# Pacing of the indirect scatter and gather DMAs on GpSimd in the FFN stage, with a small idle instruction after each one

A Trainium2 kernel in raw Bass, reviewed for correctness before it was run.

## The reference

~~~python
import numpy as np
import jax
import jax.numpy as jnp
def _softmax(x, axis=-1):
    return jax.nn.softmax(x, axis=axis)
def _gelu(x):
    return jax.nn.gelu(x, approximate=True)
def _silu(x):
    return jax.nn.silu(x)
def _sigmoid(x):
    return jax.nn.sigmoid(x)
def _layernorm(x, axis=-1, eps=1e-05):
    m = jnp.mean(x, axis=axis, keepdims=True)
    v = jnp.var(x, axis=axis, keepdims=True)
    return (x - m) / jnp.sqrt(v + eps)
def _scatter_add(tgt, idx, src, axis=0):
    return tgt.at[idx].add(src)
def _segment_sum(src, seg, n):
    return jax.ops.segment_sum(src, seg, n)
kernel_name = 'mk_macaron_d1_jaxref_r4_f7536b'
def setup_inputs(seed: int=0):
    np.random.seed(seed)
    _w = jnp.asarray
    def _L0_attn_setup():
        import jax, jax.numpy as jnp
        import numpy as np
        D_MODEL = 256
        D_STATE = 64
        D_HEAD = 64
        N_HEADS = 16
        D_INNER = D_HEAD * N_HEADS
        K = 4
        BATCH = 4
        SEQ = 1024
        LN_EPS = 1e-05
        def _ssd_scan(xh, Bm, Cm, A_param):
            A_disc = jnp.exp(-jnp.exp(A_param))
            def step(h, inp):
                x_t, B_t, C_t = inp
                h = h * A_disc + B_t[:, None, None, :] * x_t[..., None]
                y_t = jnp.einsum('bhdn,bn->bhd', h, C_t)
                return (h, y_t)
            b = xh.shape[0]
            h0 = jnp.zeros((b, N_HEADS, D_HEAD, D_STATE), xh.dtype)
            xs = (jnp.swapaxes(xh, 0, 1), jnp.swapaxes(Bm, 0, 1), jnp.swapaxes(Cm, 0, 1))
            _, ys = jax.lax.scan(step, h0, xs)
            return jnp.swapaxes(ys, 0, 1)
        key = jax.random.key(seed)
        k0, k1, k2, k3, k4 = jax.random.split(key, 5)
        x = jax.random.normal(k0, (BATCH, SEQ, D_MODEL), jnp.float32)
        in_proj_w = jax.random.normal(k1, (2 * D_INNER + 2 * D_STATE, D_MODEL), jnp.float32) / np.sqrt(D_MODEL).astype(np.float32)
        conv_w = jax.random.normal(k2, (D_INNER, 1, K), jnp.float32) * 0.5
        conv_b = jax.random.normal(k3, (D_INNER,), jnp.float32) * 0.1
        A_param = jnp.broadcast_to(-jnp.log(jnp.arange(1, D_STATE + 1, dtype=jnp.float32))[None, None, :], (N_HEADS, D_HEAD, D_STATE))
        ln_w = jnp.ones((D_INNER,), jnp.float32)
        ln_b = jnp.zeros((D_INNER,), jnp.float32)
        out_proj_w = jax.random.normal(k4, (D_MODEL, D_INNER), jnp.float32) / np.sqrt(D_INNER).astype(np.float32)
        return {'x': x, 'in_proj_w': in_proj_w, 'conv_w': conv_w, 'conv_b': conv_b, 'A_param': A_param, 'ln_w': ln_w, 'ln_b': ln_b, 'out_proj_w': out_proj_w}
    _L0_attn_in = _L0_attn_setup()
    def _L0_ffn_setup():
        import jax, jax.numpy as jnp
        import numpy as np
        B, S, H = (1, 512, 256)
        E, K = (16, 4)
        G, TG = (4, 2)
        I_MOE = 128
        N_SH = 2
        SCALE = 2.5
        def _mlp(x, gw, uw, dw):
            return jax.nn.silu(x @ gw.T) * (x @ uw.T) @ dw.T
        def _route(x2d, router_weight, e_bias):
            T = x2d.shape[0]
            scores = jax.nn.sigmoid(x2d @ router_weight.T)
            sc = scores + e_bias[None, :]
            group_scores = jnp.sum(jax.lax.top_k(sc.reshape(T, G, E // G), 2)[0], axis=-1)
            _, gidx = jax.lax.top_k(group_scores, TG)
            gmask = jnp.zeros((T, G), sc.dtype).at[jnp.arange(T)[:, None], gidx].set(1.0)
            smask = jnp.repeat(gmask, E // G, axis=1)
            masked = jnp.where(smask > 0, sc, 0.0)
            _, tidx = jax.lax.top_k(masked, K)
            tw = jnp.take_along_axis(scores, tidx, axis=1)
            tw = tw / (jnp.sum(tw, axis=-1, keepdims=True) + 1e-20)
            tw = tw * SCALE
            return (tidx, tw)
        def _moe_forward(hidden_states, router_weight, e_bias, gate_w, up_w, down_w, sh_gate_w, sh_up_w, sh_down_w):
            orig_shape = hidden_states.shape
            x = hidden_states.reshape(-1, H)
            T = x.shape[0]
            tidx, tw = _route(x, router_weight, e_bias)
            g = jnp.einsum('th,eih->tei', x, gate_w)
            u = jnp.einsum('th,eih->tei', x, up_w)
            h = jax.nn.silu(g) * u
            yo = jnp.einsum('tei,ehi->teh', h, down_w)
            combine = jnp.zeros((T, E), tw.dtype).at[jnp.arange(T)[:, None], tidx].add(tw)
            routed = jnp.einsum('te,teh->th', combine, yo)
            shared = _mlp(hidden_states.reshape(-1, H), sh_gate_w, sh_up_w, sh_down_w)
            return (routed + shared).reshape(orig_shape)
        key = jax.random.key(seed)
        ks = jax.random.split(key, 9)
        s = 0.02
        return {'hidden_states': jax.random.normal(ks[0], (B, S, H), jnp.float32), 'router_weight': jax.random.normal(ks[1], (E, H), jnp.float32) * s, 'e_bias': jnp.zeros((E,), jnp.float32), 'gate_w': jax.random.normal(ks[2], (E, I_MOE, H), jnp.float32) * s, 'up_w': jax.random.normal(ks[3], (E, I_MOE, H), jnp.float32) * s, 'down_w': jax.random.normal(ks[4], (E, H, I_MOE), jnp.float32) * s, 'sh_gate_w': jax.random.normal(ks[5], (N_SH * I_MOE, H), jnp.float32) * s, 'sh_up_w': jax.random.normal(ks[6], (N_SH * I_MOE, H), jnp.float32) * s, 'sh_down_w': jax.random.normal(ks[7], (H, N_SH * I_MOE), jnp.float32) * s}
    _L0_ffn_in = _L0_ffn_setup()
    _d = {'L0_attn_x': _L0_attn_in['x'], 'L0_attn_in_proj_w': _L0_attn_in['in_proj_w'], 'L0_attn_conv_w': _L0_attn_in['conv_w'], 'L0_attn_conv_b': _L0_attn_in['conv_b'], 'L0_attn_A_param': _L0_attn_in['A_param'], 'L0_attn_ln_w': _L0_attn_in['ln_w'], 'L0_attn_ln_b': _L0_attn_in['ln_b'], 'L0_attn_out_proj_w': _L0_attn_in['out_proj_w'], 'L0_ffn_router_weight': _L0_ffn_in['router_weight'], 'L0_ffn_e_bias': _L0_ffn_in['e_bias'], 'L0_ffn_gate_w': _L0_ffn_in['gate_w'], 'L0_ffn_up_w': _L0_ffn_in['up_w'], 'L0_ffn_down_w': _L0_ffn_in['down_w'], 'L0_ffn_sh_gate_w': _L0_ffn_in['sh_gate_w'], 'L0_ffn_sh_up_w': _L0_ffn_in['sh_up_w'], 'L0_ffn_sh_down_w': _L0_ffn_in['sh_down_w']}
    _x0 = _d['L0_attn_x']
    _d['L0_attn_x'] = jax.random.normal(jax.random.fold_in(jax.random.key(seed), 1), (4, 1024, 256), dtype=_x0.dtype)
    del _x0
    return _d
def reference(L0_attn_x, L0_attn_in_proj_w, L0_attn_conv_w, L0_attn_conv_b, L0_attn_A_param, L0_attn_ln_w, L0_attn_ln_b, L0_attn_out_proj_w, L0_ffn_router_weight, L0_ffn_e_bias, L0_ffn_gate_w, L0_ffn_up_w, L0_ffn_down_w, L0_ffn_sh_gate_w, L0_ffn_sh_up_w, L0_ffn_sh_down_w):
    def _L0_attn_ref(x, in_proj_w, conv_w, conv_b, A_param, ln_w, ln_b, out_proj_w):
        import jax, jax.numpy as jnp
        import numpy as np
        D_MODEL = 256
        D_STATE = 64
        D_HEAD = 64
        N_HEADS = 16
        D_INNER = D_HEAD * N_HEADS
        K = 4
        BATCH = 4
        SEQ = 1024
        LN_EPS = 1e-05
        def _ssd_scan(xh, Bm, Cm, A_param):
            A_disc = jnp.exp(-jnp.exp(A_param))
            def step(h, inp):
                x_t, B_t, C_t = inp
                h = h * A_disc + B_t[:, None, None, :] * x_t[..., None]
                y_t = jnp.einsum('bhdn,bn->bhd', h, C_t)
                return (h, y_t)
            b = xh.shape[0]
            h0 = jnp.zeros((b, N_HEADS, D_HEAD, D_STATE), xh.dtype)
            xs = (jnp.swapaxes(xh, 0, 1), jnp.swapaxes(Bm, 0, 1), jnp.swapaxes(Cm, 0, 1))
            _, ys = jax.lax.scan(step, h0, xs)
            return jnp.swapaxes(ys, 0, 1)
        b, L, _ = x.shape
        xBC = x @ in_proj_w.T
        xc = xBC[..., :D_INNER]
        z = xBC[..., D_INNER:2 * D_INNER]
        Bm = xBC[..., 2 * D_INNER:2 * D_INNER + D_STATE]
        Cm = xBC[..., 2 * D_INNER + D_STATE:]
        xt = jnp.swapaxes(xc, 1, 2)
        y = jax.lax.conv_general_dilated(xt, conv_w, window_strides=(1,), padding=[(K - 1, 0)], feature_group_count=D_INNER, dimension_numbers=('NCH', 'OIH', 'NCH'))
        xc = jnp.swapaxes(y + conv_b[None, :, None], 1, 2)
        xc = jax.nn.silu(xc)
        xh = xc.reshape(b, L, N_HEADS, D_HEAD)
        yssd = _ssd_scan(xh, Bm, Cm, A_param).reshape(b, L, D_INNER)
        yg = yssd * jax.nn.silu(z)
        mu = yg.mean(-1, keepdims=True)
        var = yg.var(-1, keepdims=True)
        yn = (yg - mu) / jnp.sqrt(var + LN_EPS) * ln_w + ln_b
        return yn @ out_proj_w.T
    def _L0_ffn_ref(hidden_states, router_weight, e_bias, gate_w, up_w, down_w, sh_gate_w, sh_up_w, sh_down_w):
        import jax, jax.numpy as jnp
        import numpy as np
        B, S, H = (1, 512, 256)
        E, K = (16, 4)
        G, TG = (4, 2)
        I_MOE = 128
        N_SH = 2
        SCALE = 2.5
        def _mlp(x, gw, uw, dw):
            return jax.nn.silu(x @ gw.T) * (x @ uw.T) @ dw.T
        def _route(x2d, router_weight, e_bias):
            T = x2d.shape[0]
            scores = jax.nn.sigmoid(x2d @ router_weight.T)
            sc = scores + e_bias[None, :]
            group_scores = jnp.sum(jax.lax.top_k(sc.reshape(T, G, E // G), 2)[0], axis=-1)
            _, gidx = jax.lax.top_k(group_scores, TG)
            gmask = jnp.zeros((T, G), sc.dtype).at[jnp.arange(T)[:, None], gidx].set(1.0)
            smask = jnp.repeat(gmask, E // G, axis=1)
            masked = jnp.where(smask > 0, sc, 0.0)
            _, tidx = jax.lax.top_k(masked, K)
            tw = jnp.take_along_axis(scores, tidx, axis=1)
            tw = tw / (jnp.sum(tw, axis=-1, keepdims=True) + 1e-20)
            tw = tw * SCALE
            return (tidx, tw)
        def _moe_forward(hidden_states, router_weight, e_bias, gate_w, up_w, down_w, sh_gate_w, sh_up_w, sh_down_w):
            orig_shape = hidden_states.shape
            x = hidden_states.reshape(-1, H)
            T = x.shape[0]
            tidx, tw = _route(x, router_weight, e_bias)
            g = jnp.einsum('th,eih->tei', x, gate_w)
            u = jnp.einsum('th,eih->tei', x, up_w)
            h = jax.nn.silu(g) * u
            yo = jnp.einsum('tei,ehi->teh', h, down_w)
            combine = jnp.zeros((T, E), tw.dtype).at[jnp.arange(T)[:, None], tidx].add(tw)
            routed = jnp.einsum('te,teh->th', combine, yo)
            shared = _mlp(hidden_states.reshape(-1, H), sh_gate_w, sh_up_w, sh_down_w)
            return (routed + shared).reshape(orig_shape)
        return _moe_forward(hidden_states, router_weight, e_bias, gate_w, up_w, down_w, sh_gate_w, sh_up_w, sh_down_w)
    x = L0_attn_x
    x = x + 0.5 * _L0_ffn_ref(_layernorm(x, axis=-1), L0_ffn_router_weight, L0_ffn_e_bias, L0_ffn_gate_w, L0_ffn_up_w, L0_ffn_down_w, L0_ffn_sh_gate_w, L0_ffn_sh_up_w, L0_ffn_sh_down_w)
    x = x + _L0_attn_ref(_layernorm(x, axis=-1), L0_attn_in_proj_w, L0_attn_conv_w, L0_attn_conv_b, L0_attn_A_param, L0_attn_ln_w, L0_attn_ln_b, L0_attn_out_proj_w)
    x = x + 0.5 * _L0_ffn_ref(_layernorm(x, axis=-1), L0_ffn_router_weight, L0_ffn_e_bias, L0_ffn_gate_w, L0_ffn_up_w, L0_ffn_down_w, L0_ffn_sh_gate_w, L0_ffn_sh_up_w, L0_ffn_sh_down_w)
    return x
_drawn_inputs = setup_inputs
def setup_inputs(seed=0):
    import zlib
    import numpy as np
    out = dict(_drawn_inputs(seed))
    spreads = {'L0_attn_ln_w': (1.0, 0.2), 'L0_attn_ln_b': (0.0, 0.1), 'L0_ffn_e_bias': (0.0, 0.52)}
    factors = {'L0_ffn_router_weight': 8.0,
     'L0_ffn_gate_w': 4.041,
     'L0_ffn_up_w': 4.003,
     'L0_ffn_down_w': 4.011,
     'L0_ffn_sh_gate_w': 3.55,
     'L0_ffn_sh_up_w': 3.536,
     'L0_ffn_sh_down_w': 3.525}
    for name, (base, spread) in spreads.items():
        noise = np.random.default_rng([zlib.crc32(name.encode()), seed]).standard_normal(out[name].shape)
        drawn = base * np.exp(spread * noise) if base else spread * noise
        out[name] = jnp.asarray(drawn.astype(out[name].dtype))
    for name, factor in factors.items():
        out[name] = (out[name] * factor).astype(out[name].dtype)
    return out
~~~

## The kernel before

This version passed the check below.

Parts that the change does not touch are left out, as marked.

~~~python
from contextlib import ExitStack
from dataclasses import dataclass, field
import math
import concourse.bass as bass
from concourse import mybir
P = 128
D = 256
KT = D // P
TOK = 4096
TILE = 512
SUB = TILE // P
NT = TOK // TILE
E = 16
SH = 2
NU = SH + E
GROUPS = 4
EPG = E // GROUPS
NB = TOK // P
GT = (3, 3, 2)
NG = len(GT)
TILE0 = [sum(GT[0:g]) for g in range(NG)]
GB = [SUB * n for n in GT]
GMAX = max(GB)
NP = NB // 2
PAIR0 = [2 * t for t in TILE0]
PAD = E * (P - 1)
BLOCKS = [sum(GB[0:g + 1]) for g in range(NG)]
TILES = -(-((4 * TOK + PAD + (E - 4) * (P - 1)) // P) // 4) * 4
READY = [(4 * P * n - PAD) // P // 4 * 4 for n in BLOCKS[0:-1]] + [TILES]
USED = [-(-((4 * P * n + PAD) // P) // 4) * 4 for n in BLOCKS[0:-1]] + [TILES]
TILE_AT = [0] + READY[0:-1]
RP = [(b - a) // 2 for a, b in zip(TILE_AT, READY)]
XQ = 4
YO = 4
GBUF = 4
REST_SCATTER = (0, 0, 0)
REST_GATHER = (0, 0, 0)
PIECES_W = [(0, SH), (SH, SH + 6), (SH + 6, SH + 11), (SH + 11, NU)]
FIRST_NORMALIZE = {("route", 5): 3, ("both", 6): 4, ("both", 8): 5, ("shared", 2): 6, ("shared", 3): 7}
SECOND_NORMALIZE = {("route", 1): 2, ("shared", 2): 3, ("both", 6): 4, ("both", 8): 5, ("route", 10): 6, ("shared", 4): 7}
HEAD = 7
START = HEAD - 1
AHEAD = 2
TURN_H = 2
DOWN_ROUTED = 4
DOWN_SHARED = 3
COMBINE = 4
DIRECT = 3
PER = 6
WORDS = [(2 * n + PER - 1) // PER for n in RP]
LOGITS = ((0, 0), (1, 0), (0, 2 * P))
ROUND = 12582912.0
SENTINEL = -3.0e38
TAKEN = -2.0e38
LN_EPS = 1e-5
DI = 1024
CT = DI // P
NST = 64
HALF = P // 2
TAPS = 4
BATCH = 4
PAIRS = DI // 2
COL_Z, COL_BC, COL_CB = DI, 2 * DI, 2 * DI + P
NCOL = 2 * DI + 2 * P
MAX_RATE = 1.25
F32 = mybir.dt.float32
F32R = mybir.dt.float32r
U32 = mybir.dt.uint32
I32 = mybir.dt.int32
ALU = mybir.AluOpType
ACT = mybir.ActivationFunctionType
AX = mybir.AxisListType
def pairs_of_tiles(eng, body):
    for par in range(2):
        body(par, par)
    with eng.Fori(1, NT // 2 - 1) as i:
        for par in range(2):
            body(i * 2 + par, par)
    for par in range(2):
        body(NT - 2 + par, par)
def more(t, ahead):
    return not isinstance(t, int) or t + ahead < NT
def ffn_events(fresh):
    for r in range(0, 6):
        yield "route", r
    for r in range(0, 2 if fresh else 4):
        yield "shared", r
    for r in range(6, 10):
        yield "both", r
    for r in range(10, 12):
        yield "route", r
    if fresh:
        for r in range(2, 4):
            yield "shared", r
    else:
        yield "shared", 4
    for r in range(12, 16):
        yield "route", r
    if fresh:
        yield "shared", 4
    yield "shared", 5
    if fresh:
        for r in (10, 11):
            yield "shared", r
    for g in range(NG):
        for i in range(RP[g]):
            yield "routed", (g, i)
        if g == 0 and not fresh:
            for r in (10, 11):
                yield "shared", r
    for r in (12, 13, 14, 15):
        yield "shared", r
UNITS_OF = {"route": 0, "both": SH, "shared": SH, "routed": 1}
@dataclass
class Slot:
    event: int
    first: bool
    last: bool
    unit: int | None = None
    turns: list = field(default_factory=list)
    turn_h: int | None = None
    down: int | None = None
class Slots:
    def __init__(self, events):
        self.events = events
        self.slots, self.first, self.of_unit, self.units, self.of_output = [], {}, [], [], []
        outputs = [(kind, n) for kind, n in events if kind != "route"]
        for k in range(START, len(events)):
            kind, n = events[k]
            self.first[k] = len(self.slots)
            for u in range(max(1, UNITS_OF[kind])):
                slot = Slot(k, u == 0, u + 1 >= UNITS_OF[kind])
                if UNITS_OF[kind]:
                    slot.unit = len(self.units)
                    self.units.append((kind, n, u))
                    self.of_unit.append(len(self.slots))
                self.slots.append(slot)
        self.count = len(self.slots)
        for k in range(START + 1, len(events)):
            self.slots[self.turned_in(k)].turns.append(k)
        done = [s for s in self.slots if s.unit is not None and s.last]
        for yy, slot in enumerate(done):
            routed = self.units[slot.unit][0] == "routed"
            if routed:
                self.slots[self.of_unit[slot.unit] + TURN_H].turn_h = slot.unit
            at = self.of_unit[slot.unit] + (DOWN_ROUTED if routed else DOWN_SHARED)
            if at >= self.count:
                at = len(self.slots)
                self.slots.append(Slot(len(events), False, False))
            self.slots[at].down = yy
            self.of_output.append(slot.unit)
    def turned_in(self, k):
        return max(self.first[k] - AHEAD, 0)
    def routed_before(self, j):
        return sum(kind == "routed" for kind, _, _ in self.units[0:j])
    def of_pair(self, n):
        return [self.of_unit[j] for j, (kind, _, _) in enumerate(self.units) if kind == "routed"][n]
    def combine(self, g, b):
        return self.of_pair(USED[g] // 2 - 1) + DOWN_ROUTED + COMBINE + 8 * b // 5
    def stored_ahead_of(self, g, b):
        late = [n for n in range(sum(RP)) if self.of_pair(n) + DOWN_ROUTED >= self.combine(g, b) + 1]
        return late[0] if late else sum(RP)
class Places:
    def __init__(self, nc, label, base):
        self.nc, self.label, self.end, self.of = nc, label, base, {}
    def put(self, name, shape, dt=F32, at=None):
        start = self.end if at is None else at
        size = (math.prod(shape[1:]) * 4 + 31) // 32 * 32
        if at is None:
            self.end += size
        self.of[name] = start
        return self.nc.alloc_sbuf_tensor_at(f"{self.label}_{name}", shape, dt, offset=start)
def ffn_stage(nc, whole, consts, label, base, banks, src, dst, scratch, w, shared_sems, nth, spots=None):
    ident, upper, ones_m = consts["ident"], consts["upper"], consts["ones"]
    places = Places(nc, label, base)
    def sb(name, shape, dt=F32):
        return places.put(name, shape, dt, spots and spots[name])
    def sem(name):
        if name not in shared_sems:
            shared_sems[name] = whole.enter_context(nc.semaphore(f"ffn_{name}"))
        return shared_sems[name]
    def sems(name, n):
        return [sem(f"{name}{i}") for i in range(n)]
    xT_ps, gu_ps, hT_ps, y_ps = banks
    fresh = nth == 0
    xT_bank = [xT_ps[:, 0], xT_ps[:, 1]] if fresh else [hT_ps[:, 0], xT_ps[:, 1]]
    hT_bank = [hT_ps[:, 0], hT_ps[:, 1]] if fresh else [hT_ps[:, 1], xT_ps[:, 0]]
    LAST = tuple(("shared", r) for r in (12, 13, 14, 15))
    EVENTS = list(ffn_events(fresh))
    OUTPUTS = [(kind, n) for kind, n in EVENTS if kind != "route"]
    def turned(k):
        return xT_bank[k % 2 if fresh or k >= HEAD else 0]
    wgu = sb("wgu", [P, E, KT, 2 * P])
    wd = sb("wd", [P, E, D])
    xq = sb("xq", [P, XQ, SUB, D])
    yo = sb("yo", [P, YO, TILE])
    xn = sb("xn", [P, NB, D])
    xin = sb("xin", [P, NT, SUB, D])
    gbuf = sb("gbuf", [P, GBUF, 4, D])
    xT = sb("xT", [P, 2, TILE])
    sg = sb("sg", [P, 2, 2 * P])
    h = sb("h", [P, 2, 2 * P])
    hT = sb("hT", [P, 4, 2 * P])
    wgu_sh = sb("wgu_sh", [P, SH, KT, 2 * P])
    wd_sh = sb("wd_sh", [P, SH, D])
    blank = gbuf[:, 0]
    score_of = [sb("score0", [P, GMAX * E]), sb("score1", [P, GMAX * E])]
    sc_of = sb("sc", [P, GMAX * E])
    pmax_of = sb("pmax", [P, GMAX * GROUPS * 2])
    pmin_of = sb("pmin", [P, GMAX * GROUPS * 2])
    top1_of = sb("top1", [P, GMAX * GROUPS])
    mid1_of = sb("mid1", [P, GMAX * GROUPS])
    mid2_of = sb("mid2", [P, GMAX * GROUPS])
    gsum_of = sb("gsum", [P, GMAX * GROUPS])
    grank_of = sb("grank", [P, GMAX * GROUPS])
    beats_of = sb("beats", [P, GMAX * GROUPS])
    gmask_of = sb("gmask", [P, GMAX * GROUPS], U32)
    seek_of = sb("seek", [P, GMAX * (E + 4)])
    found_of = sb("found", [P, GMAX * (E + 4)])
    top8_of = sb("top8", [P, GMAX * 8])
    mask_of = sb("mask", [P, GMAX * E])
    wt_of = sb("wt", [P, GMAX * E])
    tsum_of = sb("tsum", [P, GMAX])
    counts_of = sb("counts", [P, 2 * GMAX * E])
    tot_of = sb("tot", [P, GMAX * E])
    run_of = sb("run", [P, GMAX * E])
    s8_of = sb("s8", [P, GMAX * 8])
    si_of = sb("si", [P, 3 * GMAX * 4], I32)
    wr = sb("wr", [P, KT, E])
    bias = sb("bias", [P, E])
    later = sb("later", [P, GROUPS])
    half_neg = sb("half_neg", [P, SUB])
    idle = sb("idle", [P, 2 * NB])
    bn = sb("bn", [P, SUB, 6])
    mv = sb("mv", [P, NT, SUB, 2])
    var = sb("var", [P, NT, SUB])
    rstd = sb("rstd", [P, NT, SUB])
    nbias = sb("nbias", [P, NT, SUB])
    bounds = sb("bounds", [P, NG * 2 * E])
    sign = sb("sign", [P, NG * 2 * E])
    sizes = sb("sizes", [P, 2 * E])
    starts = sb("starts", [P, 2 * E])
    open_at, open_end, space, rest_of, limit, jump, leap = (sb(n, [P, E]) for n in
                                                            "open_at open_end space rest_of limit jump leap".split())
    seg_long, seg_short = sb("seg_long", [P, E, GB[0]]), sb("seg_short", [P, E, GB[2]])
    seg = [seg_long, seg_long, seg_short]
    rows = [sb(f"rows{g}", [P, GB[g], 4], U32) for g in range(NG)]
    w4 = [sb(f"w4_{g}", [P, GB[g], 4]) for g in range(NG)]
    e_of = sb("e_of", [P, 1])
    words = [sb(f"words{g}", [1, WORDS[g]], I32) for g in range(NG)]
    small_in = sem("small_in")
    w_in = sems("w_in", len(PIECES_W))
    init_done = sem("init_done")
    filled = sems("filled", NG)
    x_in = sems("x_in", NT)
    q_in = sems("q_in", XQ)
    var_ready = sem("var_ready")
    rstd_ready = sem("rstd_ready")
    nbias_ready = sem("nbias_ready")
    xn_ready = sem("xn_ready")
    xT_in_psum = sem("xT_in_psum")
    xT_ready = sem("xT_ready")
    logits_in_psum = sem("logits_in_psum")
    score_ready = sem("score_ready")
    mask_ready = sem("mask_ready")
    counts_in_psum = sem("counts_in_psum")
    counts_copied = sem("counts_copied")
    rows_ready = sem("rows_ready")
    weights_ready = sem("weights_ready")
    e_ready = sem("e_ready")
    words_in_psum = sem("words_in_psum")
    words_ready = sem("words_ready")
    scattered = sems("scattered", NG)
    slot_done = sem("slot_done")
    silu_done = sem("silu_done")
    gated = sem("gated")
    hT_copied = sem("hT_copied")
    part_out = sem("part_out")
    y_out = sem("y_out")
    yo_stored = sems("yo_stored", YO)
    gathered = sems("gathered", GBUF)
    combined = sem("combined")
    stored = sems("stored", NT)
    chain = sem("chain")
    xg, yg = scratch["xg"], scratch["yg"]
    src_v = src.rearrange("(t p s) d -> t p s d", p=P, s=SUB)
    dst_v = dst.rearrange("(t p s) d -> t p s d", p=P, s=SUB)
    xg_v, yg_v = (a.rearrange("(q p s) d -> q p s d", p=P, s=SUB) for a in (xg, yg))
    at_event = {e: k for k, e in enumerate(EVENTS)}
    FILL = [0] + [n // 4 for n in USED]
    FINAL = [("shared", 14), ("shared", 15)]
    ROUTES = [(k, n) for k, (kind, n) in enumerate(EVENTS) if kind in ("route", "both")]
    COUNT_AT = [("shared", 0) if fresh else ("route", 5), ("route", 15), ("routed", (0, 5))]
    PACK_AT = [("both", 6) if fresh else ("shared", 3), ("shared", 5) if fresh else ("routed", (0, 1)), ("routed", (0, 11))]
    shifted = DIRECT if fresh else 0
    def group_of_pair(r):
        return max(g for g in range(NG) if PAIR0[g] <= r)
    def routed_before(g):
        return sum(RP[0:g])
    def routed_pair(n):
        g = max(g for g in range(NG) if routed_before(g) <= n)
        return g, n - routed_before(g)
    def outputs_before(kinds, yy):
        return sum(kind in kinds for kind, _ in OUTPUTS[0:yy])
    SLOTS = Slots(EVENTS)
    UNITS = SLOTS.units
    def after_event(k):
        return START if k < START else k + 1
    def sync(sp, other):
        def load_weights(piece):
            a, b = PIECES_W[piece]
            to_gu, to_d = (wgu_sh, wd_sh) if piece == 0 else (wgu[:, a - SH:b - SH], wd[:, a - SH:b - SH])
            sp.dma_start(to_gu.rearrange("p n k c -> p n (k c)"), w["gate_up"][:, a:b, :]).then_inc(w_in[piece], 16)
            sp.dma_start(to_d[:], w["down"][:, a:b, :]).then_inc(w_in[piece], 16)
        def fill(g):
            for q in range(FILL[g], FILL[g + 1]):
                sp.dma_start(xg_v[q], blank).then_inc(filled[g], 16)
        def load_quad(load):
            for g in range(NG):
                if 2 * load == routed_before(g):
                    sp.wait_ge(scattered[g], 16 * 4 * GB[g] * (nth + 1))
            if load >= XQ:
                sp.wait_ge(slot_done, SLOTS.turned_in(at_event["routed", routed_pair(2 * (load - XQ) + 1)]) + 1)
            sp.dma_start(xq[:, load % XQ], xg_v[load]).then_inc(q_in[load % XQ], 16)
        def store_y(n):
            sp.wait_ge(y_out, n + 1)
            sp.dma_start(yg_v[n // 2][:, 2 * (n % 2):2 * (n % 2) + 2, :],
                         yo[:, n % YO, :].rearrange("p (s d) -> p s d", s=2)).then_inc(yo_stored[n % YO], 16)
        def store_tile(t):
            sp.wait_ge(combined, SUB * (t + 1))
            sp.dma_start(dst_v[t], xin[:, t]).then_inc(stored[t], 16)
        sp.dma_start(wr[:], w["router"]).then_inc(small_in, 16)
        sp.dma_start(bias[:], w["e_bias"].partition_broadcast(P)).then_inc(small_in, 16)
        def load_tiles(ts):
            for t in ts:
                sp.dma_start(xin[:, t], src_v[t]).then_inc(x_in[t], 16)
        if fresh:
            load_tiles(range(NT))
            load_weights(0)
        else:
            load_tiles(range(4))
            load_weights(0)
            yield
            load_tiles(range(4, NT - 1))
            yield
            load_tiles((NT - 1,))
        next(other, None)
        if fresh:
            sp.wait_ge(init_done, 5)
            fill(0)
        for piece in range(1, len(PIECES_W)):
            load_weights(piece)
        if fresh:
            fill(1)
            fill(2)
        pairs = sum(RP)
        early = (DOWN_ROUTED + AHEAD) // 2
        for q in range(XQ + early):
            load_quad(q)
        ahead = [SLOTS.stored_ahead_of(group_of_pair(2 * t), SUB * (t + 1) - 1 - 2 * PAIR0[group_of_pair(2 * t)])
                 for t in range(TILE0[NG - 1])]
        for n in range(pairs):
            store_y(n)
            if n % 2 == 0 and XQ + early + n // 2 < pairs // 2:
                load_quad(XQ + early + n // 2)
            for t in range(TILE0[NG - 1]):
                if ahead[t] == n:
                    store_tile(t)
            if n == pairs - 16:
                next(other, None)
        next(other, None)
        for t in range(NT):
            if t >= TILE0[NG - 1] or ahead[t] == pairs:
                store_tile(t)
        for t in range(NT):
            sp.wait_ge(stored[t], 16)
    def gpsimd(pool, other):
        G = nc.gpsimd
        pool.wait_ge(consts["ready"], consts["count"])
        G.memset(half_neg[:], -0.5).then_inc(init_done, 1)
        G.memset(seg_long[:], 1.0).then_inc(init_done, 1)
        G.memset(seg_short[:], 1.0).then_inc(init_done, 1)
        G.memset(sign[:], 1.0).then_inc(init_done, 1)
        pool.wait_ge(init_done, 4)
        if fresh:
            G.memset(blank, 0.0).then_inc(init_done, 1)
        G.memset(seg_long[:, :, 0:1], 0.0).then_inc(init_done, 1)
        G.memset(seg_short[:, :, 0:1], 0.0).then_inc(init_done, 1)
        G.memset(sign[:, E - 1::E], 1.0 - E).then_inc(init_done, 1)
        pool.wait_ge(init_done, 7 + fresh)
        yield
        def rstd_of(t):
            pool.wait_ge(var_ready, t + 1)
            G.tensor_tensor(rstd[:, t], var[:, t], half_neg[:], ALU.pow).then_inc(rstd_ready, 1)
        rests = [0]
        def rest():
            G.tensor_tensor(idle[:, rests[0]:rests[0] + 1], ones_m[:, 0:1], half_neg[:, 0:1], ALU.pow)
            rests[0] += 1
        def scatter(g, b):
            if REST_SCATTER[g] and b and b % REST_SCATTER[g] == 0:
                rest()
            for k in range(4):
                G.indirect_dma_start(xg[0:USED[g] * P, :], bass.IndirectOffsetOnAxis(ap=rows[g][:, b, k:k + 1], axis=0),
                                     xn[:, SUB * TILE0[g] + b, :], None, bounds_check=USED[g] * P - 1,
                                     oob_is_err=False).then_inc(scattered[g], 16)
        def scatter_group(g):
            pool.wait_ge(rows_ready, g + 1)
            if fresh:
                pool.wait_ge(filled[g], 16 * (FILL[g + 1] - FILL[g]))
            for b in range(GB[g]):
                scatter(g, b)
                if fresh and g == 0 and b < 4:
                    rstd_of(4 + b)
                if not fresh and g == 0 and b in (1, 2, 4, 6):
                    rstd_of({1: 4, 2: 5, 4: 6, 6: 7}[b])
        def gather_group(g):
            upto = USED[g] // 2
            for s in range(YO):
                pool.wait_ge(yo_stored[s], 16 * len(range(s, upto, YO)))
            for b in range(GB[g]):
                n = SUB * TILE0[g] + b
                if n >= GBUF:
                    pool.wait_ge(combined, n - GBUF + 1)
                if REST_GATHER[g] and b and b % REST_GATHER[g] == 0:
                    rest()
                for k in range(4):
                    G.indirect_dma_start(gbuf[:, n % GBUF, k, :], None, yg[0:USED[g] * P, :],
                                         bass.IndirectOffsetOnAxis(ap=rows[g][:, b, k:k + 1], axis=0),
                                         bounds_check=USED[g] * P - 1,
                                         oob_is_err=False).then_inc(gathered[n % GBUF], 16)
                if g == NG - 1 and b in (2, 3, 4):
                    next(other, None)
        if fresh:
            for t in range(4):
                rstd_of(t)
        else:
            for t in range(4):
                rstd_of(t)
                yield
        next(other, None)
        scatter_group(0)
        next(other, None)
        scatter_group(1)
        scatter_group(2)
        next(other, None)
        gather_group(0)
        gather_group(1)
        next(other, None)
        gather_group(2)
    def scalar(act, other):
        A = nc.scalar
        def normalize(t):
            act.wait_ge(x_in[t], 16)
            act.wait_ge(nbias_ready, t + 1 - shifted)
            for s in range(SUB):
                A.activation(xn[:, t * SUB + s, :], xin[:, t, s, :], ACT.Identity, bias=nbias[:, t, s:s + 1],
                             scale=rstd[:, t, s:s + 1]).then_inc(xn_ready, 1)
        def take_xT(k):
            if k <= START:
                act.wait_ge(xT_in_psum, k + 1)
            A.copy(xT[:, k % 2], turned(k)).then_inc(xT_ready, 1)
        def squash(g):
            if g == 0:
                act.wait_ge(logits_in_psum, 2 * GT[0])
            if g == 2:
                act.wait_ge(weights_ready, 1)
            bank, col = LOGITS[g]
            A.activation(score_of[g % 2][:, 0:GB[g] * E], hT_bank[bank][:, col:col + GB[g] * E],
                         ACT.Sigmoid).then_inc(score_ready, 1)
        def silu(j):
            if UNITS[j][0] == "routed":
                A.activation(sg[:, j % 2, :].rearrange("p (s i) -> p s i", s=2),
                             gu_ps[:, j % 2].rearrange("p (s c) -> p s c", s=2)[:, :, 0:P], ACT.Silu).then_inc(silu_done, 1)
            else:
                A.activation(sg[:, j % 2, :], gu_ps[:, j % 2, 0:2 * P], ACT.Silu).then_inc(silu_done, 1)
        def take_y(yy):
            n = SLOTS.routed_before(SLOTS.of_output[yy])
            if n >= YO:
                act.wait_ge(yo_stored[n % YO], 16 * (n // YO))
            A.copy(yo[:, n % YO, :], y_ps[:, yy % 2]).then_inc(y_out, 1)
        if fresh:
            act.wait_ge(init_done, 1)
            A.activation(sg[:, 0, 0:SUB], half_neg[:], ACT.Sigmoid)
            yield
        else:
            normalize(0)
            yield
        take_xT(0)
        yield
        if fresh:
            yield
        for k, (kind, n) in enumerate(EVENTS[0:START]):
            if fresh and n == 5:
                squash(0)
            take_xT(k + 1)
            if not fresh:
                yield
            if not fresh and n == 5:
                squash(0)
                yield
            if fresh and (kind, n) in FIRST_NORMALIZE:
                normalize(FIRST_NORMALIZE[kind, n])
            if n < 2 and not fresh:
                normalize(n + 1)
                yield
            if not fresh and (kind, n) in SECOND_NORMALIZE and n != 1:
                normalize(SECOND_NORMALIZE[kind, n])
        for s, slot in enumerate(SLOTS.slots):
            event = EVENTS[slot.event] if slot.event < len(EVENTS) else None
            if slot.first:
                if event in (("shared", 4), ("routed", (0, 0))):
                    next(other, None)
                if fresh and event in FIRST_NORMALIZE:
                    normalize(FIRST_NORMALIZE[event])
            act.wait_ge(slot_done, s + 1)
            if slot.unit is not None:
                silu(slot.unit)
            for k in slot.turns:
                take_xT(k)
            if slot.down is not None and OUTPUTS[slot.down][0] == "routed":
                take_y(slot.down)
            if slot.last:
                if event == ("route", 11):
                    squash(1)
                if event == ("route", 15):
                    squash(2)
                if not fresh and event in SECOND_NORMALIZE:
                    normalize(SECOND_NORMALIZE[event])
                if event in LAST:
                    next(other, None)
    def vector(dve, other):
        V = nc.vector
        links = [0]
        def link(ins):
            links[0] += 1
            ins.then_inc(chain, 1)
            dve.wait_ge(chain, links[0])
        def new_chain():
            dve.sem_clear(chain)
            links[0] = 0
        def statistics(t):
            new_chain()
            dve.wait_ge(x_in[t], 16)
            for s in range(SUB):
                link(V.bn_stats(bn[:, s, :], xin[:, t, s, :]))
            for s in range(SUB):
                link(V.bn_aggr(mv[:, t, s, :], bn[:, s, :]))
            V.tensor_scalar(var[:, t], mv[:, t, :, 1], LN_EPS, None, ALU.add).then_inc(var_ready, 1)
        def shift_of(t):
            dve.wait_ge(rstd_ready, t + 1)
            V.scalar_tensor_tensor(out=nbias[:, t], in0=mv[:, t, :, 0], scalar=-1.0, in1=rstd[:, t],
                                   op0=ALU.mult, op1=ALU.mult).then_inc(nbias_ready, 1)
        def normalize(t):
            dve.wait_ge(rstd_ready, t + 1)
            for s in range(SUB):
                V.tensor_scalar(xn[:, t * SUB + s, :], xin[:, t, s, :], mv[:, t, s, 0:1], rstd[:, t, s:s + 1],
                                ALU.subtract, ALU.mult).then_inc(xn_ready, 1)
        def by_block(tile, g, c):
            return tile[:, 0:GB[g] * c].rearrange("p (s c) -> p s c", c=c)
        def by_group(tile, g):
            return tile[:, 0:GB[g] * E].rearrange("p (s g c) -> p s g c", g=GROUPS, c=EPG)
        def pair_of(tile, g):
            return tile[:, 0:GB[g] * GROUPS * 2].rearrange("p (s g c) -> p s g c", g=GROUPS, c=2)
        def route_group_sums(g):
            new_chain()
            dve.wait_ge(score_ready, g + 1)
            v, pmax, pmin = by_group(sc_of, g), pair_of(pmax_of, g), pair_of(pmin_of, g)
            top1, mid1, mid2, gsum = (by_block(a, g, GROUPS) for a in (top1_of, mid1_of, mid2_of, gsum_of))
            link(V.tensor_tensor(by_block(sc_of, g, E), by_block(score_of[g % 2], g, E),
                                 bias[:].unsqueeze(1).broadcast_to([P, GB[g], E]), ALU.add))
            link(V.tensor_tensor(pmax, v[:, :, :, 0:EPG:2], v[:, :, :, 1:EPG:2], ALU.max))
            link(V.tensor_tensor(pmin, v[:, :, :, 0:EPG:2], v[:, :, :, 1:EPG:2], ALU.min))
            link(V.tensor_tensor(top1, pmax[:, :, :, 0], pmax[:, :, :, 1], ALU.max))
            link(V.tensor_tensor(mid1, pmax[:, :, :, 0], pmax[:, :, :, 1], ALU.min))
            link(V.tensor_tensor(mid2, pmin[:, :, :, 0], pmin[:, :, :, 1], ALU.max))
            link(V.tensor_tensor(mid1, mid1, mid2, ALU.max))
            link(V.tensor_tensor(gsum, top1, mid1, ALU.add))
        def route_group_ranks(g):
            new_chain()
            gsum, grank, beats, gmask = (by_block(a, g, GROUPS) for a in (gsum_of, grank_of, beats_of, gmask_of))
            seek = by_block(seek_of, g, E + 4)
            link(V.tensor_copy(grank, later[:].unsqueeze(1).broadcast_to([P, GB[g], GROUPS])))
            for d in range(1, GROUPS):
                m = GROUPS - d
                link(V.tensor_tensor(beats[:, :, 0:m], gsum[:, :, 0:m], gsum[:, :, d:], ALU.is_ge))
                link(V.tensor_tensor(grank[:, :, d:], grank[:, :, d:], beats[:, :, 0:m], ALU.add))
                link(V.tensor_tensor(grank[:, :, 0:m], grank[:, :, 0:m], beats[:, :, 0:m], ALU.subtract))
            link(V.tensor_scalar(gmask, grank, 2.0, None, ALU.is_lt))
            link(V.memset(seek[:, :, 0:E], 0.0))
            link(V.copy_predicated(seek[:, :, 0:E].rearrange("p s (g c) -> p s g c", c=EPG),
                                   gmask.unsqueeze(3).broadcast_to([P, GB[g], GROUPS, EPG]), by_group(sc_of, g)))
        def route_top_experts(g):
            new_chain()
            seek, found, top8 = by_block(seek_of, g, E + 4), by_block(found_of, g, E + 4), by_block(top8_of, g, 8)
            for s in range(GB[g]):
                ins = V.max(top8[:, s, :], seek[:, s, :])
            link(ins)
            link(V.memset(top8[:, :, 4:8], SENTINEL))
            for s in range(GB[g]):
                ins = V.match_replace(found[:, s, :], top8[:, s, :], seek[:, s, :], TAKEN)
            link(ins)
            V.tensor_tensor(by_block(mask_of, g, E), found[:, :, 0:E], seek[:, :, 0:E],
                            ALU.not_equal).then_inc(mask_ready, 1)
        def copy_counts(g, k):
            dve.wait_ge(counts_in_psum, g + 1)
            V.tensor_copy(counts_of[:, 0:2 * GB[g] * E], turned(k)[:, 0:2 * GB[g] * E]).then_inc(counts_copied, 1)
            dve.wait_ge(counts_copied, g + 1)
        def place_bases(g):
            new_chain()
            tot = tot_of[:, 0:E * GB[g]].rearrange("p (e s) -> p e s", e=E)
            run = run_of[:, 0:E * GB[g]].rearrange("p (e s) -> p e s", e=E)
# ... lines 612 to 625 left out
            link(V.tensor_scalar(part, rest_of[:], 0.0, None, ALU.is_gt))
            link(V.tensor_tensor_scan(ends, ones_m[:, 0:2 * E], sizes[:],
                                      bounds[:, 2 * E * g - 1:2 * E * g] if g else 0.0, ALU.mult, ALU.add))
            link(V.tensor_tensor(starts[:], ends, sizes[:], ALU.subtract))
# ... lines 630 to 725 left out
        def combine(g, b):
# ... lines 727 to 729 left out
            dve.wait_ge(part_out, outputs_before(("both", "shared"), [m for _, m in OUTPUTS].index(r)) + 1)
            dve.wait_ge(gathered[n % GBUF], 64 * (nth * NB // GBUF + n // GBUF + 1))
            for k in range(4):
                ins = V.scalar_tensor_tensor(out=xin[:, n // SUB, n % SUB, :], in0=gbuf[:, n % GBUF, k, :],
# ... lines 734 to 900 left out
    def tensor(pe, other):
        T = nc.tensor
# ... lines 903 to 984 left out
        def count(g, k):
            pe.wait_ge(mask_ready, g + 1)
            m, n = mask_of[:, 0:GB[g] * E], GB[g] * E
            T.matmul(turned(k)[:, 0:n], upper[:], m, start=True, stop=True)
            T.matmul(turned(k)[:, n:2 * n], ones_m[:], m, start=True, stop=True).then_inc(counts_in_psum, 1)
        def pack(g, k):
            pe.wait_ge(e_ready, g + 1)
# ... lines 992 to 1056 left out
def attn_stage(nc, whole, consts, label, first, banks, src, dst, scratch, w, used):
# ... lines 1058 to 1062 left out
    def sem(name):
        return whole.enter_context(nc.semaphore(f"{label}_{name}"))
    xu_ps, zy_ps, mm_ps, y_ps = banks
    K = 1024
# ... lines 1067 to 1078 left out
    S = sb("S", [P, DI], F32, "xin", 20 * K)
# ... lines 1080 to 1103 left out
    flag = sb("flag", [P, 1], I32)
    half_neg = sb("half_neg", [P, SUB])
    bn = sb("bn", [P, SUB, 6])
    mv = sb("mv", [P, SUB, 2])
# ... lines 1108 to 1143 left out
    HALF_COL = NCOL // 2
    PIECES = [(HALF_COL, NCOL), (0, HALF_COL)]
    SPLIT = [(0, 3 * P), (3 * P, HALF_COL)]
# ... lines 1147 to 1151 left out
    INIT_P = 16
# ... lines 1153 to 1249 left out
    def gpsimd(pool, after_it):
# ... lines 1251 to 1258 left out
        G = nc.gpsimd
# ... lines 1260 to 1275 left out
        make(G.iota(expo[:, 3, :], [[1, P]], base=1, **kw))
        make(G.memset(half_neg[:], -0.5))
        make(G.memset(zeros[:], 0.0))
        make(G.memset(ones, 1.0))
# ... lines 1280 to 1286 left out
        def rstd_of(t):
            pool.wait_ge(s["var_ready"], t + 1)
            G.tensor_tensor(rstd[:], var[:], half_neg[:], ALU.pow).then_inc(s["rstd_ready"], 1)
        def scale_bc(t, par, parts=range(4)):
            pool.wait_ge(s["bc_copied"], 2 * (t + 1))
# ... lines 1292 to 1345 left out
        def tile(t, par):
            nx = 1 - par
            for q in range(SUB):
# ... lines 1349 to 1360 left out
                pool.wait_ge(s["yvar_ready"], c + 1)
                link(G.tensor_tensor(yrstd[:], yvar[:], half_neg[:, 0:1], ALU.pow))
                G.tensor_tensor(ynb[:], yneg[:], yrstd[:], ALU.mult).then_inc(s["ynb_ready"], 1)
                if q == 1 or q == SUB - 1 and more(t, 1):
# ... lines 1365 to 1386 left out
    def scalar(act, after_it):
        A = nc.scalar
# ... lines 1389 to 1562 left out
    def vector(dve, after_it):
        V = nc.vector
# ... lines 1565 to 1998 left out
def second_spots(first, attn):
    K = 1024
# ... lines 2001 to 2019 left out
def program(nc, x, in_proj, out_proj, conv_w, conv_b, ln_w, ln_b, A, A_pairs, gate_up, down, router, e_bias, out):
    def scratch(name, shape):
        return nc.dram_tensor(name, shape, F32, kind="Internal").ap()
# ... lines 2023 to 2026 left out
    with ExitStack() as whole:
        def const(name, shape):
            return whole.enter_context(nc.sbuf_tensor(name, shape, F32))
        ident, upper, ones = const("ident", [P, P]), const("upper", [P, P]), const("ones", [P, P])
        row_no, nibble = const("row_no", [P, NG]), const("nibble", [P, max(WORDS)])
        ready = whole.enter_context(nc.semaphore("ident_ready"))
# ... lines 2033 to 2055 left out
        banks = [whole.enter_context(nc.psum_tensor(f"ps{i}", [P, 2, TILE], F32)) for i in range(4)]
# ... lines 2057 to 2087 left out
def kernel(**inputs):
# ... lines 2089 to 2103 left out
    arrays = dict(
# ... lines 2105 to 2111 left out
        A=i[attn + "A_param"].reshape(DI, NST),
# ... lines 2113 to 2120 left out
    for name, a in arrays.items():
        data[f"in_{name}"] = np.ascontiguousarray(a)
        args.append(nc.dram_tensor(f"in_{name}", a.shape, mybir.dt.from_np(a.dtype), kind="ExternalInput").ap())
    args.append(nc.dram_tensor("out", (TOK, D), F32, kind="ExternalOutput").ap())
# ... lines 2125 to 2128 left out
~~~

## The change

The FFN stage issues its token scatters and gathers as long runs of indirect DMAs from GpSimd. The change puts a tiny GpSimd instruction after every indirect DMA, in place of the optional rest every few blocks, which was switched off. The rest becomes a one-column `memset` into the scratch tile `idle`, cheaper than the former `pow` and with no inputs. The scratch keeps its size of `RESTS = 2 * NB` columns, and the rests go round it.

~~~diff
--- before.py
+++ after.py
@@ -32,10 +32,9 @@
 RP = [(b - a) // 2 for a, b in zip(TILE_AT, READY)]
 XQ = 4
 YO = 4
 GBUF = 4
-REST_SCATTER = (0, 0, 0)
-REST_GATHER = (0, 0, 0)
+RESTS = 2 * NB
 PIECES_W = [(0, SH), (SH, SH + 6), (SH + 6, SH + 11), (SH + 11, NU)]
 FIRST_NORMALIZE = {("route", 5): 3, ("both", 6): 4, ("both", 8): 5, ("shared", 2): 6, ("shared", 3): 7}
 SECOND_NORMALIZE = {("route", 1): 2, ("shared", 2): 3, ("both", 6): 4, ("both", 8): 5, ("route", 10): 6, ("shared", 4): 7}
 HEAD = 7
@@ -229,9 +228,9 @@
     wr = sb("wr", [P, KT, E])
     bias = sb("bias", [P, E])
     later = sb("later", [P, GROUPS])
     half_neg = sb("half_neg", [P, SUB])
-    idle = sb("idle", [P, 2 * NB])
+    idle = sb("idle", [P, RESTS])
     bn = sb("bn", [P, SUB, 6])
     mv = sb("mv", [P, NT, SUB, 2])
     var = sb("var", [P, NT, SUB])
     rstd = sb("rstd", [P, NT, SUB])
@@ -393,17 +392,17 @@
             pool.wait_ge(var_ready, t + 1)
             G.tensor_tensor(rstd[:, t], var[:, t], half_neg[:], ALU.pow).then_inc(rstd_ready, 1)
         rests = [0]
         def rest():
-            G.tensor_tensor(idle[:, rests[0]:rests[0] + 1], ones_m[:, 0:1], half_neg[:, 0:1], ALU.pow)
+            c = rests[0] % RESTS
+            G.memset(idle[:, c:c + 1], 0.0)
             rests[0] += 1
         def scatter(g, b):
-            if REST_SCATTER[g] and b and b % REST_SCATTER[g] == 0:
-                rest()
             for k in range(4):
                 G.indirect_dma_start(xg[0:USED[g] * P, :], bass.IndirectOffsetOnAxis(ap=rows[g][:, b, k:k + 1], axis=0),
                                      xn[:, SUB * TILE0[g] + b, :], None, bounds_check=USED[g] * P - 1,
                                      oob_is_err=False).then_inc(scattered[g], 16)
+                rest()
         def scatter_group(g):
             pool.wait_ge(rows_ready, g + 1)
             if fresh:
                 pool.wait_ge(filled[g], 16 * (FILL[g + 1] - FILL[g]))
@@ -420,15 +419,14 @@
             for b in range(GB[g]):
                 n = SUB * TILE0[g] + b
                 if n >= GBUF:
                     pool.wait_ge(combined, n - GBUF + 1)
-                if REST_GATHER[g] and b and b % REST_GATHER[g] == 0:
-                    rest()
                 for k in range(4):
                     G.indirect_dma_start(gbuf[:, n % GBUF, k, :], None, yg[0:USED[g] * P, :],
                                          bass.IndirectOffsetOnAxis(ap=rows[g][:, b, k:k + 1], axis=0),
                                          bounds_check=USED[g] * P - 1,
                                          oob_is_err=False).then_inc(gathered[n % GBUF], 16)
+                    rest()
                 if g == NG - 1 and b in (2, 3, 4):
                     next(other, None)
         if fresh:
             for t in range(4):
~~~

## The check

The check is the build for the chip, then a run in the instruction-level simulator with its race detector on. The run must end, and the outputs must be finite and agree with the reference within bounds. The ways it can end:

A. it passes
B. a data race: two accesses to the same memory (SBUF, PSUM or DRAM) that nothing orders, a PSUM bank conflict among them
C. a semaphore race: a wait that different increments can meet, or an increment or clear that is not ordered with a wait and can change what the wait sees
D. deadlock or hang: instructions wait on each other for ever, whether the build finds the cycle, the simulator stops, or the run times out
E. NaN or inf turns up in an output or on the way
F. wrong values: finite, but they differ from the reference by more than the check allows
G. a read of memory that was never written or still holds another tile's data, or an access out of bounds
H. the build refuses the kernel: no space, an operand or instruction that the hardware rules do not allow, or a check of the builder such as low-precision accumulation
I. the chip stops the program with an error

## The review, before the run

The change touches one buffer, `idle`, and one engine, GpSimd. No semaphore increment or wait is added or removed, so the review turns on who orders the writes of `idle`.

**Counts.** `GB` is (12, 12, 8), so there are 32 blocks, each with four indirect DMAs. `scatter` now makes 128 rests per FFN stage and `gather_group` another 128, so `rests[0]` runs to 256. `RESTS` is `2 * NB` = 64. With `c = rests[0] % RESTS`, every column is written four times in a stage. The old code wrote `idle[:, rests[0]:rests[0] + 1]`, a new column each time, and 64 columns covered its largest possible number of rests. It therefore never wrote a byte twice in a stage.

**What orders rest i and rest i + 64.** `G.memset(idle[:, c:c + 1], 0.0)` has no `then_inc`, so no wait can name it. With no explicit drain between, it can be ordered only through a later GpSimd instruction whose increment leads to something GpSimd later waits on.
- Fresh stage, group 0: `rstd_of(4 + b)` follows blocks 0 to 3, so rests 0 to 15 lie before a `rstd_ready` increment. Rests 0 to 7 reach the `rows_ready` wait of group 1 through tiles 4 and 5. Rests 8 to 15 may do so through tiles 6 and 7.
- - Rests 16 to 47 (blocks 4 to 11) have no GpSimd compute increment after them that comes back through the `rows_ready` wait of group 1.
- Group 1 makes rests 48 to 95. Rest 80 (group 1, block 8) writes column 16, as rest 16 (group 0, block 4) did. Between them stands `pool.wait_ge(rows_ready, g + 1)`. In the fresh stage that comes from `place_rows` at `("route", 15)`, ahead of every routed event, so it does not depend on `scattered[0]` either.
- The `filled` wait belongs to SP's zero fill and says nothing about the rests.

So rests 80 to 95 against 16 to 31 have only program order on GpSimd between them. Later wraps in the gather may be covered by `combined`, if issuing an indirect DMA counts as following the preceding memset.

**Does program order suffice?** On the chip, one Q7 core serves the same 16 partitions in both memsets and the value is always 0.0, so the result is harmless. The detector judges order, not values. The kernel treats a same-engine overwrite as needing a wait. `pool.wait_ge(init_done, 4)` stands between `G.memset(seg_long[:], 1.0)` and the memset of its first column. `link(ins)` stands between `V.max` into `top8` and `V.memset(top8[:, :, 4:8], SENTINEL)`. The old unique columns point the same way. The remaining doubt is whether the detector excuses two writes by one in-order engine.

**Checked and found safe.**
- Bounds: `c` is at most 63 in a 64-column tile, so indexing past the end is excluded.
- Space: `idle` keeps its size, so no later offset in `Places` moves.
- Reads: nothing shown reads `idle`, and the memset has no inputs, so no NaN or wrong value can come from it.
- Operands: an fp32 memset of one SBUF column on GpSimd is legal and touches no PSUM.
- DMA counts: `scattered[g]` still gets 64 per block, against `16 * 4 * GB[g] * (nth + 1)`. `gathered` still gets 64 per use, as `combine` expects.
- Deadlock: a rest waits on nothing, and the `next(other, None)` points are unchanged.
- Neighbouring stages: `idle` was already reserved for rests in both phases, so an overlap with attention tensors is unlikely, though that placement is not shown. Some GpSimd increments in the attention stage follow the last rest.
- Timing: GpSimd runs a little later, and every consumer waits on semaphores.

The least trusted place is `c = rests[0] % RESTS` with its unsignalled memset, first in the scatter of group 1.

A 0.35, B 0.57, C 0.01, D 0.01, E 0.01, F 0.01, G 0.02, H 0.02, I 0.00

Forecast: B.

## The result

The version failed with a data race.

~~~text
RaceCondition: Single-core race (core 0)
WRITE(f1_idle_131) without proper synchronization with prior op WRITE(f1_idle_131) which is Pool instruction #85, but this WRITE is only synchronized with Pool instructions through #83.
Prior Instruction I-2115 :  PL Memset out=[dt.float32@f1_idle_131_set+16:[[64, 128], [1, 1]]] mode=Const constant=0 
Current Instruction I-2375 :  PL Memset out=[dt.float32@f1_idle_131_set+16:[[64, 128], [1, 1]]] mode=Const constant=0 
~~~

## The repair

A later version passed the same check. Against the failing version:

~~~diff
--- before.py
+++ after.py
@@ -27,19 +27,19 @@
 BLOCKS = [sum(GB[0:g + 1]) for g in range(NG)]
 TILES = -(-((4 * TOK + PAD + (E - 4) * (P - 1)) // P) // 4) * 4
 READY = [(4 * P * n - PAD) // P // 4 * 4 for n in BLOCKS[0:-1]] + [TILES]
 USED = [-(-((4 * P * n + PAD) // P) // 4) * 4 for n in BLOCKS[0:-1]] + [TILES]
 TILE_AT = [0] + READY[0:-1]
 RP = [(b - a) // 2 for a, b in zip(TILE_AT, READY)]
 XQ = 4
 YO = 4
 GBUF = 4
-RESTS = 2 * NB
+RESTS = 4 * NB
 PIECES_W = [(0, SH), (SH, SH + 6), (SH + 6, SH + 11), (SH + 11, NU)]
 FIRST_NORMALIZE = {("route", 5): 3, ("both", 6): 4, ("both", 8): 5, ("shared", 2): 6, ("shared", 3): 7}
 SECOND_NORMALIZE = {("route", 1): 2, ("shared", 2): 3, ("both", 6): 4, ("both", 8): 5, ("route", 10): 6, ("shared", 4): 7}
 HEAD = 7
 START = HEAD - 1
 AHEAD = 2
 TURN_H = 2
 DOWN_ROUTED = 4
 DOWN_SHARED = 3
@@ -387,27 +387,27 @@
         G.memset(seg_short[:, :, 0:1], 0.0).then_inc(init_done, 1)
         G.memset(sign[:, E - 1::E], 1.0 - E).then_inc(init_done, 1)
         pool.wait_ge(init_done, 7 + fresh)
         yield
         def rstd_of(t):
             pool.wait_ge(var_ready, t + 1)
             G.tensor_tensor(rstd[:, t], var[:, t], half_neg[:], ALU.pow).then_inc(rstd_ready, 1)
         rests = [0]
         def rest():
-            c = rests[0] % RESTS
-            G.memset(idle[:, c:c + 1], 0.0)
+            G.tensor_tensor(idle[:, rests[0]:rests[0] + 1], ones_m[:, 0:1], half_neg[:, 0:1], ALU.pow)
             rests[0] += 1
         def scatter(g, b):
             for k in range(4):
                 G.indirect_dma_start(xg[0:USED[g] * P, :], bass.IndirectOffsetOnAxis(ap=rows[g][:, b, k:k + 1], axis=0),
                                      xn[:, SUB * TILE0[g] + b, :], None, bounds_check=USED[g] * P - 1,
                                      oob_is_err=False).then_inc(scattered[g], 16)
-                rest()
+                if k % 2:
+                    rest()
         def scatter_group(g):
             pool.wait_ge(rows_ready, g + 1)
             if fresh:
                 pool.wait_ge(filled[g], 16 * (FILL[g + 1] - FILL[g]))
             for b in range(GB[g]):
                 scatter(g, b)
                 if fresh and g == 0 and b < 4:
                     rstd_of(4 + b)
                 if not fresh and g == 0 and b in (1, 2, 4, 6):
@@ -419,19 +419,20 @@
             for b in range(GB[g]):
                 n = SUB * TILE0[g] + b
                 if n >= GBUF:
                     pool.wait_ge(combined, n - GBUF + 1)
                 for k in range(4):
                     G.indirect_dma_start(gbuf[:, n % GBUF, k, :], None, yg[0:USED[g] * P, :],
                                          bass.IndirectOffsetOnAxis(ap=rows[g][:, b, k:k + 1], axis=0),
                                          bounds_check=USED[g] * P - 1,
                                          oob_is_err=False).then_inc(gathered[n % GBUF], 16)
-                    rest()
+                    if k % 2:
+                        rest()
                 if g == NG - 1 and b in (2, 3, 4):
                     next(other, None)
         if fresh:
             for t in range(4):
                 rstd_of(t)
         else:
             for t in range(4):
                 rstd_of(t)
                 yield
~~~

## Which parts matter

Each of these was run through the same check:

- the repair without its part at lines 396 to 397 (from `c = rests[0] % RESTS`) of the failing version: passed the check
- only the part of the repair at lines 396 to 397 (from `c = rests[0] % RESTS`) of the failing version: was refused by the build ("IndexError: slice (Some(64), Some(65), None) for dimension 1 is out of range [0, 64] for [128, 64] /   line 440, in gpsimd: scatter_group(1) /   line 409, in scatter_group: scatter(g, b)")
- the repair without its part at lines 36 to 36 (from `RESTS = 2 * NB`) of the failing version: was refused by the build ("IndexError: slice (Some(64), Some(65), None) for dimension 1 is out of range [0, 64] for [128, 64] /   line 2065, in all_stages: for _ in f1[name](eng, middle): /   line 445, in gpsimd: gather_group(0)")
- the repair without its part at lines 404 to 404 (from `rest()`) of the failing version: was refused by the build ("IndexError: slice (Some(128), Some(129), None) for dimension 1 is out of range [0, 128] for [128, 128] /   line 2064, in all_stages: for _ in f1[name](eng, middle): /   line 444, in gpsimd: gather_group(0)")
- the repair without its part at lines 428 to 428 (from `rest()`) of the failing version: was refused by the build ("IndexError: slice (Some(128), Some(129), None) for dimension 1 is out of range [0, 128] for [128, 128] /   line 2064, in all_stages: for _ in f1[name](eng, middle): /   line 445, in gpsimd: gather_group(1)")
- only the part of the repair at lines 36 to 36 (from `RESTS = 2 * NB`) of the failing version: failed with a data race, as before

## Why

**The lines.** The failing version calls `rest()` after every indirect DMA and wraps its columns:

`c = rests[0] % RESTS`
`G.memset(idle[:, c:c + 1], 0.0)`

`GB` is (12, 12, 8), which is 32 blocks. Four rests per block in `scatter` and four in `gather_group` make 256 rests per FFN stage. `RESTS = 2 * NB` is 64, so rest i and rest i + 64 write the same bytes. The memset carries no `then_inc`, so no wait can name it. The message fits a detector that counts it as finished when a later GpSimd increment leads to something GpSimd then waits on.

**The message.** The access pattern has rows of 64 elements, so `+16` reads as column 16, which rests 16, 80, 144 and 208 write. Rest 80 has 80 rests, 8 `rstd_of` calls and at least 7 setup memsets before it, so the prior operation, Pool instruction #85, must be rest 16. Rest 16 is group 0, block 4, k = 0. The first overwrite of that column is rest 80: group 1, which starts at rest 48, block 8, k = 0.

In the fresh stage `rstd_of(7)` follows block 3. After it come one indirect DMA and then rest 16, so if that DMA counts as one Pool instruction, `rstd_of(7)` is #83. That fits "only synchronized with Pool instructions through #83". The increment of `rstd_ready` is the last one the detector could carry back to GpSimd through the `rows_ready` wait of group 1. Rests 0 to 15 lie before it, which is why column 16 is the first to be reported. That `f1` is the fresh stage is inferred: in the other stage `rstd_of` follows blocks 1, 2, 4 and 6, which would put 28 rests before an increment.

**The repair.** It calls `rest()` only for odd k, so there are 64 rests in the scatters and 64 in the gathers, and it sets `RESTS = 4 * NB`, which is 128. Each column is written once per stage and no pair of rests is left to order. This removes the conflict; it does not merely hide it from the check.

The return from `memset` to `pow`, and the dropped modulo, have nothing to do with the cure. The repair without that part passed: with 128 rests in 128 columns, `% RESTS` never wraps. That part alone was refused at column 64.

`RESTS = 4 * NB` alone still raced, because 256 rests still wrap in 128 columns. The details of that message are not shown. Leaving out the `RESTS` line, or either `if k % 2:`, was refused by the build. Those refusals come from the unwrapped index of the repaired `rest()`, at column 64 or 128. They confirm the counts but do not test the race itself.

**Not settled.** With only `RESTS` raised, every wrap pairs a scatter rest with a gather rest, yet it is not shown which pair raced. Keeping a rest after every DMA with 256 columns, if the layout has room for them, or giving the rests an increment and a wait, would also be expected to pass (not run).

## On a chip

No harm is to be expected on a chip: both memsets write 0.0, and no line shown reads `idle`. By the Trainium skill's GPSIMD Engine Reference, each core serves the same 16 partitions in every instruction and takes up the next one when its share is done, so the same core writes each byte both times. This rests on that page and the code; no chip run is shown.

## The review in hindsight

The review named the fault and its place: "So rests 80 to 95 against 16 to 31 have only program order on GpSimd between them." The message is about column 16, the first of that range.

The deciding step was to count 256 rests against 64 columns and then ask which GpSimd increment follows each rest. Putting rests 0 to 15 ahead of `rstd_of(7)` gave the boundary that the message reports. It also saw that the group 1 `rows_ready` wait need not follow the rests of blocks 4 to 11.

Its open question was whether the detector excuses two writes by one engine. It leaned on `pool.wait_ge(init_done, 4)`, which stands between a memset and a second memset of some of the same bytes, and that reading held.

The remark that later gather wraps "may be covered by `combined`" was left unproved. The run with only `RESTS` raised, where every wrap joins a scatter rest to a gather rest, raced. It pairs other rests, but it shows that a gather rest can race as well. There is no real flaw in the forecast.

## What to carry to other kernels

When a change reuses a scratch buffer round a ring, count the writes per stage against the slots and find the wait that orders each second write after the first. Program order on one engine did not satisfy the race detector here, even for two writes of the same constant that nothing shown reads. For a write without an increment, look for a later increment on a compute instruction of its engine whose effect comes back to that engine before the overwrite. Enlarging the ring is no cure by itself while writes that nothing orders still share a column: 128 columns for 256 writes raced again.
